# A change to a kernel

A Trainium2 kernel in raw Bass. Each change is traced through the code before it is run; then its result is given, and at the end why.

## The inputs

The reference program's inputs, by name, type and shape:

~~~text
x: float32 [16, 128, 128]
ctx_1024: float32 [16, 77, 128]
L0_attn_Wq: float32 [128, 128]
L0_attn_bq: float32 [128]
L0_attn_Wk: float32 [128, 128]
L0_attn_bk: float32 [128]
L0_attn_Wv: float32 [128, 128]
L0_attn_bv: float32 [128]
L0_attn_Wo: float32 [128, 128]
L0_attn_bo: float32 [128]
L0_attn_rel_table: float32 [129, 8]
L0_xattn_Wq: float32 [128, 1024]
L0_xattn_Wk: float32 [128, 1024]
L0_xattn_Wv: float32 [128, 1024]
L0_xattn_Wo: float32 [1024, 128]
L0_ffn_router_w: float32 [8, 128]
L0_ffn_router_b: float32 [8]
L0_ffn_experts_inter: float32 [7, 128, 512]
L0_ffn_experts_out: float32 [7, 512, 128]
L1_attn_q_w: float32 [128, 128]
L1_attn_k_w: float32 [128, 128]
L1_attn_v_w: float32 [128, 128]
L1_attn_Wq: float32 [16, 16, 8]
L1_attn_Wk: float32 [16, 16, 8]
L1_attn_g_w: float32 [256, 128]
L1_attn_g_b: float32 [256]
L1_attn_base_decay_logits: float32 [16, 16]
L1_attn_out_w: float32 [128, 128]
L1_attn_out_b: float32 [128]
L1_attn_ln_g: float32 [128]
L1_attn_ln_b: float32 [128]
L1_xattn_in_proj_weight: float32 [384, 128]
L1_xattn_in_proj_bias: float32 [384]
L1_xattn_out_proj_weight: float32 [128, 128]
L1_xattn_out_proj_bias: float32 [128]
L1_ffn_w1: float32 [512, 128]
L1_ffn_conv_w: float32 [512, 1, 3]
L1_ffn_conv_b: float32 [512]
L1_ffn_w2: float32 [128, 512]
~~~

## The kernel

This version passes the check below. Parts that the changes do not touch are left out, as marked.

~~~python
from contextlib import ExitStack
import numpy as np
import concourse.bass as bass
from concourse import mybir
F32 = mybir.dt.float32
BF16 = mybir.dt.bfloat16
U32 = mybir.dt.uint32
ALU = mybir.AluOpType
ACT = mybir.ActivationFunctionType
AX = mybir.AxisListType
P = 128
B = 16
C = 77
H = 16
# ... lines 15 to 23 left out
CAP = B * P // (E + 1)
SLOTS = E * CAP
R = 16
# ... lines 27 to 32 stand in the diff
          "a0_bv": P, "a0_bq": 1, "a0_bk": 1, "head8": 4}
PART_K = {"c0_wk": H * XH}
PART_B = {"c0_wv": H * XH, "a0_wo": P, "c0_wq": H * XH, "c0_wo": XC * P, "m_router": E + 1}
PART_L = {"a1_wqs": P, "a1_wk": P, "a1_wks": P, "a1_wv": P, "a1_wg": H * R, "a1_rq": 2 * P, "a1_rk": 2 * P,
          "a1_wo": P, "c1_wq": P, "c1_wk": P, "c1_wv": P, "c1_wo": P, "a1_wq": P}
PART_F = {"f_w1": HID, "f_w2": HC * P}
COLUMNS = {"c1_bq": 1, "c1_bk": 1, "a1_gb": 2, "a1_decay": 2}
ROWS = {"a0_bo": P, "m_rb": E + 1, "a1_bo": P, "a1_lng": P, "a1_lnb": P, "c1_bv": P, "c1_bo": P}
CONSTS = {"ident": P, "tri": P, "causal": P, "cos": P, "sin": P, "time": P, "head16": 2,
          "rev": E + 1, "cap": E + 1, "base": E + 1, "trash": 2 * B, "picksel": 4 * C, "onesband": 160, "third": 3}
# ... lines 43 to 71 left out
TAIL1 = {
# ... lines 73 to 109 left out
    "act": ("b_e0:12 b_t2:9 b_t2:10 b_e3:14 b_e3:10 b_t0:14 a_e3:12 b_qlo:10 a_t2:15 a_e0:12 a_qkv:15 a_t2:12 "
# ... lines 111 to 115 left out
            "b_x:15 a_ln:12 b_x:12 b_qlo:13 b_e1:13 a_ln:14 a_v:11 a_e3:13 b_e2:14 b_ln:14 a_e0:15 b_e3:12 "
            "v0:10 v0:15 b_qlo:12 r_a:15 b_ln:8 b_e1:12 b_t2:15 b_x:14 a_v:15 a_e2:15 keys:14 b_t2:13 b_e2:12 "
            "keys:15 a_e1:14 r_a:11 r_a:9 b_e1:10 a_e1:12 b_t2:12 b_ln:12 b_r:9 b_e0:14 a_ln:15 keys:12 a_v:12 "
            "b_t2:11 b_t0:12 b_t0:13 a_e2:12 b_t0:11 a_e2:13 b_e0:11 rel2:15 b_e0:13 b_t0:10 b_e2:11 a_ln:11 "
            "b_r:8").split(),
    "pool": ("rel_fill:14 r_send:5 b_n1:11 r_send:6 r_send:3 b_n0:15 b_n0:13 b_n1:15 r_send:7 r_send:4 r_send:8 "
            "rel_fill:15 b_n0:12 r_send:9 r_send:1 r_send:10 r_send:11 b_n1:13 r_send:12 b_n1:14 r_send:13 "
            "b_n0:14 b_n1:12 r_send:14 b_n0:11 r_send:15 r_send:0 r_send:2").split(),
    "sp": "load_rel:15 store_rel:14 load_rel:14 store_rel:15".split(),
}
ORDER2 = {
    "pe": ("v1 f_turn:-2 e_out:-1 d_qk:1 e_x d_gv:1 f_down:-2 e_q d_rank:1 f_x:-1 e_s f_up:-1 e_nm d_s01:1 "
            "e_st d_s3:1 e_inj d_v:1 d_out:1 e_v d_x:2").split(),
# ... lines 129 to 135 stand in the diff
    "sp": "f_store:2".split(),
}
BEGUN1 = dict.fromkeys(("a_qkv", "rel", "rel0", "rel1", "rel2", "rel3", "rel_last", "rel_fill"), 2)
BEGUN2 = {**dict.fromkeys(("c_s0", "c_s1", "c_st", "c_ag", "c_ln", "c_norm", "d_x", "d_qk", "d_gv", "d_gates", "d_gate",
                           "d_sig", "d_fade", "d_r0", "d_r1", "d_rope", "d_rank"), 1), "gather": 2}
# ... lines 141 to 153 left out
def decoder(nc, x_in, xT_in, cT_in, w_a, w_k, w_b, w_l, w_f, w_up, w_down, columns, rows, conv, consts, out,
            rel_dram, xg_dram, yg_dram):
    with ExitStack() as ctx:
        def sb(name, shape, dt=F32):
            return ctx.enter_context(nc.sbuf_tensor(name, shape, dt))
        def sem(name):
            return ctx.enter_context(nc.semaphore(name))
        bank = [ctx.enter_context(nc.psum_tensor(f"bank{i}", [P, 512], F32)) for i in range(8)]
# ... lines 162 to 179 left out
        def w(name, a=0, b=None):
            for at, t in ((WA_AT, wa), (WK_AT, wk), (WB_AT, wb), (WL_AT, wl)):
                if name in at:
                    lo, hi = at[name]
                    return t[:, lo + a:(hi if b is None else lo + b)]
        def col(name, i=0):
            return col_sb[:, C_AT[name][0] + i:C_AT[name][0] + i + 1]
        def row(name):
            return row_sb[:, R_AT[name][0]:R_AT[name][1]]
# ... lines 189 to 191 left out
        ident = const("ident")
        picksel = const("picksel").rearrange("p (a j) -> p a j", a=4)
        x_all = sb("x_all", [P, B, P])
        xT_ld = [sb(f"xT_ld{i}", [P, P]) for i in range(4)]
        cT = sb("ctxT", [P, B, C])
        rext = sb("rext", [P, H, M])
        rel = sb("rel", [P, 2, H, P])
        k0 = sb("k0", [P, B, XC, C])
# ... lines 200 to 205 stand in the diff
        pTb = sb("pTb", [P, H, P])
        q0 = sb("q0", [P, XC, P])
# ... lines 208 to 219 left out
        xdT = sb("xdT", [P, P + 2])
# ... lines 221 to 256 left out
        scd = flat0[:, at:at + H * P].rearrange("p (h i) -> p h i", h=H)
# ... lines 258 to 269 left out
        xd = oTb[:, 2, :]
        y2, xb, xb2, xe = (oTb[:, i, :] for i in (3, 4, 5, 6))
        xTd, xTe, oTd, rbe, oTe, qe = oTa[:], xTb[:], xTr[:], rba[:], q[0][:], q[1][:]
        g = [[pTa[:, 3 * k + i, :] for i in range(3)] for k in range(2)]
# ... lines 274 to 280 stand in the diff
        cbrow = sb("cbrow", [32, HID], BF16)
        cbias = scd[0:32, 0:4, :].rearrange("p h t -> p (h t)")
        cpart = scd[0:32, 4:6, :].rearrange("p h t -> p (h t)").bitcast(BF16)
        scol = sb("scol", [P, 8])
        def strip(i):
            return slice(32 * i, 32 * i + 32)
        def half(i):
            return slice(64 * i, 64 * i + 64)
        def heads(v):
            return v.rearrange("p q (a c) -> p q a c", c=40)[:, :, :, 0:DH]
        def by_head(ap):
            return ap.rearrange("p (q a d) -> p q a d", q=4, a=4)
# ... lines 293 to 299 left out
        pre_pool, pre_act, pre_ones = sem("pre_pool"), sem("pre_act"), sem("pre_ones")
# ... lines 301 to 305 left out
        scores, maxed, exped = ({k: sem(f"{k}_{n}") for k in "ab"} for n in ("scores", "maxed", "exped"))
        a_turned, a_pT_act, a_pT_dve = sem("a_turned"), sem("a_pT_act"), sem("a_pT_dve")
        b_even, b_pT_act, b_pT_dve = sem("b_even"), sem("b_pT_act"), sem("b_pT_dve")
        values = {k: sem(f"{k}_values") for k in "abde"}
        recips = {k: sem(f"{k}_recips") for k in "abe"}
        oT_ready = {k: sem(f"{k}_oT_ready") for k in "abde"}
        proj = {k: sem(f"{k}_proj") for k in "abdef"}
        var, inv = ({k: sem(f"{k}_{n}") for k in "abcdDef"} for n in ("var", "inv"))
        normed = {k: sem(f"{k}_normed") for k in "abcDef"}
        xT_ps, xT_ready = ({k: sem(f"{k}_{n}") for k in "abcD"} for n in ("xT_ps", "xT_ready"))
        b_q, b_qlo, b_qhi = sem("b_q"), sem("b_qlo"), sem("b_qhi")
        nm_ps, nm_sb, turned = (sem(n) for n in ("nm_ps", "nm_sb", "turned"))
        v_ps, v_lo, v_hi = sem("v_ps"), sem("v_lo"), sem("v_hi")
# ... lines 319 to 325 left out
        d_qk, d_gv, d_gate0, d_gate1, d_gate, d_faded, d_v, d_rope, d_rank, d_qkd, d_att, d_masked = (sem(n) for n in (
            "d_qk", "d_gv", "d_gate0", "d_gate1", "d_gate", "d_faded", "d_v", "d_rope", "d_rank", "d_qkd", "d_att",
            "d_masked"))
        f_xd, f_xT_ps, f_xT, f_h, f_e, f_e1, f_sig, f_hq, f_hT, f_hT_sb = (sem(n) for n in (
            "f_xd", "f_xT_ps", "f_xT", "f_h", "f_e", "f_e1", "f_sig", "f_hq", "f_hT", "f_hT_sb"))
        def need(eng, s, value):
            if value > 0:
                eng.wait_ge(s, value)
# ... lines 334 to 340 left out
        def _(sp):
# ... lines 342 to 344 left out
            sp.dma_start(cT[:], cT_in).then_inc(ld_keys, 16)
# ... lines 346 to 370 left out
            sp.wait_ge(values["b"], 2 * B)
# ... lines 372 to 390 left out
        @block.gpsimd
        def _(pool):
# ... lines 393 to 406 stand in the diff
                pool.wait_ge(r_mid, 4 * t + 4)
                shape = [P, H, MAX_REL - 1]
# ... lines 409 to 419 left out
            for t in range(0, B, 4):
                G.tensor_tensor(x_all[:, t:t + 4, :], x_all[:, t:t + 4, :],
                                row("a0_bo").unsqueeze(1).broadcast_to([P, 4, P]), ALU.add).then_inc(xb_ready["d"], 1)
            rel_fill(1)
            def b_even_(j):
                def f(t):
                    pool.wait_ge(recips["b"], 2 * t + 1 + j)
                    part = slice(8 * j, 8 * j + 8)
                    G.tensor_tensor(pB[:, part, :], pB[:, part, :], recb[:, part].unsqueeze(2).broadcast_to([P, 8, C]),
                                    ALU.mult).then_inc(b_even, 1)
                return f
            def send(t):
# ... lines 432 to 434 left out
                for k in range(2):
                    G.indirect_dma_start(
                        out=xg_dram, out_offset=bass.IndirectOffsetOnAxis(
                            ap=to_slot[:, 2 * t + k:2 * t + k + 1], axis=0),
                        in_=x_all[:, t, :], in_offset=None).then_inc(st_xg, 16)
# ... lines 440 to 452 left out
            def d_res(t):
# ... lines 454 to 458 left out
                G.tensor_tensor(xb, x_all[:, t, :], row("a1_bo"), ALU.add).then_inc(xb_ready["d"], 1)
                G.tensor_tensor(xb2, x_all[:, t, :], row("a1_lnb"), ALU.add).then_inc(xb_ready["d"], 1)
            def e_res(t):
                pool.wait_ge(normed["D"], t + 1)
                need(pool, var["e"], t)
                G.tensor_tensor(xe, xD[t % 2], row("c1_bo"), ALU.add).then_inc(xb_ready["e"], 1)
            def d_fade(t):
                pool.wait_ge(d_gate, t + 1)
# ... lines 467 to 477 left out
        def _(pe):
            def mm(out_, lhsT, rhs, start=True, stop=True):
                return pe.matmul(out_, lhsT, rhs, start=start, stop=stop)
# ... lines 481 to 494 left out
            def rel_scores(t):
# ... lines 496 to 500 left out
                for i in range(4):
                    mm(bank[i][:], q[t % 3][strip(i), :], w("a0_rel")[strip(i), :]).then_inc(r_s, 1)
            def keys(first, end):
                pe.wait_ge(ld_keys, 32)
                flat = cT[:, :, :].rearrange("p b j -> p (b j)")
                for n in range(first, end):
                    c, (lo, hi) = n // 3, ((0, 6), (6, 11), (11, 16))[n % 3]
                    need(pe, k0_sb, n - 3)
                    mm(bank[4 + n % 4][:, 0:(hi - lo) * C], w("c0_wk", c * P, (c + 1) * P),
                       flat[:, lo * C:hi * C]).then_inc(k0_ps, 1)
# ... lines 511 to 513 left out
            def a_scores(t):
# ... lines 515 to 518 left out
                for i in range(4):
                    mm(bank[i][:], q[t % 3][strip(i), :], kbd[t % 3][strip(i), :, :]).then_inc(scores["a"], 1)
            def a_turn(i):
                def f(t):
                    pe.wait_ge(exped["a"], 4 * t + i + 1)
                    if t + 2 < B:
                        pe.wait_ge(r_mid, 4 * (t + 2) + i + 1)
                    need(pe, oT_ready["a"], t)
                    need(pe, var["a"], t)
                    for a in range(4):
                        last = pe.transpose(bank[i][:, a * P:(a + 1) * P], sc[:, 4 * i + a, :], ident)
                    last.then_inc(a_turned, 1)
# ... lines 531 to 542 left out
            def a_values(t):
# ... lines 544 to 548 left out
                head_sums(bank[0], pTa, P).then_inc(values["a"], 1)
            def a_out(t):
# ... lines 551 to 554 left out
                pe.wait_ge(oT_ready["a"], t + 1)
                mm(bank[1][:, 0:P], oTa[:], w("a0_wo")).then_inc(proj["a"], 1)
            def b_x(t):
# ... lines 558 to 561 left out
                pe.transpose(bank[6][:, 0:P], x1[t % 3][:], ident).then_inc(xT_ps["a"], 1)
            def b_q_(t):
                pe.wait_ge(xT_ready["a"], t + 1)
# ... lines 565 to 568 left out
                for c in range(XC):
                    last = mm(bank[4 + c // 4][:, (c % 4) * P:(c % 4 + 1) * P], w("c0_wq", c * P, (c + 1) * P), xTb[:])
                    if c % 4 == 3:
                        last.then_inc(b_q, 1)
            def b_scores(j):
                def f(t):
                    pe.wait_ge(b_qhi if j else b_qlo, t + 1)
                    if j == 0:
                        need(pe, b_pT_act, 2 * t - 1)
                        need(pe, b_pT_dve, 2 * t - 1)
                    for c in range(4 * j, 4 * j + 4):
                        for i in range(2):
                            last = mm(bank[(4 if j else 6) + i][:, (c % 4) * C:(c % 4 + 1) * C], q0[half(i), c, :],
                                      k0[half(i), t, c, :])
                            if c % 4 == 3:
                                last.then_inc(scores["b"], 1)
                return f
            def b_turn(i):
                def f(t):
                    pe.wait_ge(b_even, 2 * t + 1 + i // 2)
                    if i == 0:
                        pe.wait_ge(v_lo, t + 1)
                        if t + 1 < B:
                            pe.wait_ge(xT_ready["a"], t + 2)
                    if i == 1:
                        need(pe, var["b"], t)
                    if i == 2:
                        pe.wait_ge(v_hi, t + 1)
# ... lines 597 to 613 left out
            def b_values(j):
                def f(t):
                    if t == B - 2 and j == 0:
                        idle(3, 6)
                    pe.wait_ge(b_pT_act, 2 * t + 1 + j)
                    pe.wait_ge(b_pT_dve, 2 * t + 1 + j)
                    if t + 1 < B:
                        pe.wait_ge(maxed["b"], 4 * (t + 1) + 1 + 2 * j)
                    for u in range(2):
                        for v in range(2):
                            for s in range(4):
                                h = 4 * (2 * j + u) + s
                                last = mm(bank[4 if j else 6][strip(s), (2 * u + v) * P:(2 * u + v + 1) * P],
                                          v0[0:C, h, 32 * v:32 * v + 32], pTb[0:C, at_key(h), :])
                    last.then_inc(values["b"], 1)
                return f
            def b_out(t):
                for c in range(XC):
                    if c % 4 == 0:
                        pe.wait_ge(oT_ready["b"], 2 * t + 1 + c // 4)
                    last = mm(bank[7][:, 0:P], oTb[:, c, :], w("c0_wo", c * P, (c + 1) * P), start=(c == 0),
                              stop=(c == XC - 1))
                last.then_inc(proj["b"], 1)
            def v0_(t):
# ... lines 638 to 640 left out
                for i in range(2):
                    pe.wait_ge(maxed["b"], 4 * t + 1 + 2 * i)
                    need(pe, oT_ready["b"], 2 * (t - 1) + 1 + i)
                    mm(bank[4 if i else 6][0:C, :], cT[:, t, :], w("c0_wv", i * 512, (i + 1) * 512)).then_inc(v_ps, 1)
            def b_r(t):
# ... lines 646 to 654 left out
                pe.transpose(bank[5][:, 0:P], x_all[:, t, :], ident).then_inc(xT_ps["b"], 1)
            def b_lg(t):
                if t == B - 2:
                    idle(3, 3)
                pe.wait_ge(xT_ready["b"], t + 1)
# ... lines 660 to 689 left out
            rel_last(1)
            rel_scores(1)
# ... lines 692 to 698 stand in the diff
                "b_x": b_x, "b_q": b_q_, "b_s0": b_scores(0), "b_s1": b_scores(1), **{f"b_t{i}": b_turn(i) for i in range(4)},
                "b_v0": b_values(0), "b_v1": b_values(1), "b_out": b_out,
                "v0": v0_, "b_r": b_r, "b_lg": b_lg, "r_rank": rank}, BEGUN1, UNTIL1, TAIL1["pe"])
            pe.wait_ge(ld_wl, 16)
            flat = cT[:, :, :].rearrange("p b j -> p (b j)")
            for i, (lo, hi) in enumerate(((0, 6), (6, 11), (11, 16))):
                mm(bank[i][:, 0:(hi - lo) * C], w("c1_wk"), flat[:, lo * C:hi * C]).then_inc(k0_ps, 1)
# ... lines 706 to 724 left out
            def m_down_(n):
# ... lines 726 to 732 left out
                    last = mm(bank[7 if n % 2 else 3][:, 0:P], hid[n % 4][:, c, :],
                              w2e[:, (n % E * HC + c) * P:(n % E * HC + c + 1) * P], start=(c == 0), stop=(c == HC - 1))
# ... lines 735 to 742 stand in the diff
                for i, name in enumerate(("a1_wq", "a1_wk", "a1_wqs", "a1_wks")):
                    last = mm(bank[1][:, i * P:(i + 1) * P], w(name), xTd)
# ... lines 745 to 756 stand in the diff
                                  qk[:, i, :])
                last.then_inc(d_rank, 1)
            def d_s01(t):
# ... lines 760 to 762 left out
                pe.wait_ge(d_v, t + 1)
                for c in range(2):
                    for i, b in enumerate((1, 2, 0)):
                        last = mm(bank[b][:, c * 2 * P:(c + 1) * 2 * P], kd[strip(i), c, :], qd[strip(i), c, :, :])
                        if c:
                            last.then_inc(d_att, 1)
            def d_s3(t):
                if t == 0:
                    idle(6, 1)
                pe.wait_ge(d_masked, 4 * t + 1)
                for c in range(2):
                    last = mm(bank[1][:, c * 2 * P:(c + 1) * 2 * P], kd[strip(3), c, :], qd[strip(3), c, :, :])
                last.then_inc(d_att, 1)
            def d_values(t):
                if t == 0:
                    idle(6, 1)
                pe.wait_ge(d_masked, 4 * t + 4)
                for a in range(4):
# ... lines 781 to 787 stand in the diff
                pe.wait_ge(oT_ready["d"], t + 1)
# ... lines 789 to 813 stand in the diff
                           start=(a == 0), stop=False)
            def e_inj(t):
                less_max(bank[3:7], turned)
            def e_values(t):
                if t == B - 1:
                    idle(1, 4)
                pe.wait_ge(exped["b"], 4 * (B + t) + 4)
                head_products(bank[3], ve[t % 2], pTe, C)
# ... lines 822 to 839 stand in the diff
                last.then_inc(f_h, 1)
            def f_turn(t):
# ... lines 842 to 844 left out
                for c in range(HC):
                    last = pe.transpose(bank[7][:, c * P:(c + 1) * P], ftmp[:, c * P:(c + 1) * P], ident)
                last.then_inc(f_hT, 1)
            def f_down(t):
# ... lines 849 to 852 left out
                last.then_inc(proj["f"], 1)
# ... lines 854 to 874 left out
        def _(act):
            A = nc.scalar
            A.dma_start(wk, w_k).then_inc(ld_keys, 16)
            A.dma_start(k_sb[:], consts).then_inc(ld_c, 16)
            A.dma_start(col_sb[:], columns).then_inc(ld_c, 16)
            A.dma_start(x_all[:], x_in).then_inc(ld_x, 16)
            A.dma_start(wb[:], w_b).then_inc(ld_wb, 16)
# ... lines 882 to 888 left out
            def a_q_(t):
                act.wait_ge(a_qkv, t + 1)
                A.activation(q[t % 3][:], bank[2][:, 0:P], ACT.Identity, bias=w("a0_bq")).then_inc(a_q, 1)
            def rel_mid(i):
                def f(t):
                    if i == 0:
                        need(act, st_rel, 16 * t)
                    act.wait_ge(r_s, 4 * t + i + 1)
                    A.activation(rext[:, 4 * i:4 * i + 4, MAX_REL - 1:MAX_REL - 1 + P],
                                 bank[i][:].rearrange("p (a r) -> p a r", a=4), ACT.Copy).then_inc(r_mid, 1)
                return f
            def key_chunk(n):
# ... lines 901 to 903 left out
                A.activation(k0[:, lo:hi, c, :], bank[4 + n % 4][:, 0:(hi - lo) * C].rearrange(
                    "p (b j) -> p b j", j=C), ACT.Copy, scale=XH ** -0.5).then_inc(k0_sb, 1)
# ... lines 906 to 909 left out
            def a_exp(i):
                def f(t):
                    act.wait_ge(maxed["a"], 4 * t + i + 1)
                    for h in range(4 * i, 4 * i + 4):
                        last = A.activation(sc[:, h, :], sc[:, h, :], ACT.Exp, bias=nmxa[:, h:h + 1])
                    last.then_inc(exped["a"], 1)
                return f
            def a_turn(i):
                def f(t):
                    act.wait_ge(a_turned, 4 * t + i + 1)
                    need(act, values["a"], t)
                    A.activation(pTa[:, 4 * i:4 * i + 4, :], bank[i][:].rearrange("p (a i) -> p a i", a=4), ACT.Copy
                                 ).then_inc(a_pT_act, 1)
                return f
            def head_recips(k, b, dst):
                def f(t):
                    act.wait_ge(values[k], t + 1)
                    step(A.activation(dst, bank[b][:, P:2 * P], ACT.Ln))
                    A.activation(dst, dst, ACT.Exp, scale=-1.0).then_inc(recips[k], 1)
                return f
            def deviation(k):
                def f(t):
                    act.wait_ge(var[k], t + 1)
                    step(A.activation(lnv[k][:], mv[k][:, 1:2], ACT.Ln, bias=eps[:]))
                    A.activation(rstd[k][:], lnv[k][:], ACT.Exp, scale=-0.5).then_inc(inv[k], 1)
                return f
            def copy_T(came, b, dst, ready, lo=0, base=0):
                def f(t):
                    act.wait_ge(came, base + t + 1)
                    A.activation(dst, bank[b][:, lo:lo + P], ACT.Copy).then_inc(ready, 1)
                return f
            def b_qlo_(t):
                act.wait_ge(b_q, 2 * t + 1)
                A.activation(q0[:, 0:4, :], bank[4][:].rearrange("p (c i) -> p c i", c=4), ACT.Copy).then_inc(b_qlo, 1)
            def exp_T(i, b, dst, base=0):
                def f(t):
                    act.wait_ge(turned, 4 * (base + t) + i + 1)
                    A.activation(dst[0:C, 4 * i:4 * i + 4, :], bank[b][0:C, :].rearrange("p (a i) -> p a i", a=4),
                                 ACT.Exp).then_inc(exped["b"], 1)
                return f
            def b_exp(i):
                def f(t):
                    act.wait_ge(maxed["b"], 4 * t + i + 1)
                    part = pB[:, 4 * i:4 * i + 4, :]
                    A.activation(part, part, ACT.Exp).then_inc(exped["b"], 1)
                return f
            def b_turn(i):
                def f(t):
                    act.wait_ge(turned, 4 * t + i + 1)
                    need(act, values["b"], 2 * (t - 1) + 1 + i // 2)
                    A.activation(pTb[0:C, 4 * i:4 * i + 4, :], bank[(6, 7, 4, 5)[i]][0:C, :].rearrange(
                        "p (a i) -> p a i", a=4), ACT.Copy).then_inc(b_pT_act, 1)
                return f
            def v0_(t):
                act.wait_ge(v_ps, 2 * t + 1)
                A.activation(v0[0:C, 0:8, :], bank[6][0:C, :].rearrange("p (h d) -> p h d", d=XH), ACT.Copy
                             ).then_inc(v_lo, 1)
            def route(t):
# ... lines 968 to 971 left out
                A.activation(lg[:, lo:hi, :], lg[:, lo:hi, :], ACT.Exp).then_inc(r_exp, 1)
# ... lines 973 to 981 left out
                rel_mid(i)(1)
            for n in range(14, 18):
# ... lines 984 to 990 stand in the diff
                "a_t0": a_turn(0), "a_t2": a_turn(2), "a_v": head_recips("a", 0, rba[:]), "a_ln": deviation("a"),
                "b_x": copy_T(xT_ps["a"], 6, xTb[:], xT_ready["a"]), "b_qlo": b_qlo_,
                **{f"b_e{i}": b_exp(i) for i in range(4)},
                "b_t0": b_turn(0), "b_t2": b_turn(2), "b_ln": deviation("b"), "v0": v0_,
                "b_r": copy_T(xT_ps["b"], 5, xTr[:], xT_ready["b"]), "r_a": route}, BEGUN1, UNTIL1, TAIL1["act"])
            dlo = C_AT["a1_decay"][0]
            step(A.activation(loglam[:], col_sb[:, dlo:dlo + 2], ACT.Exp, scale=-1.0))
            step(A.activation(nloglam[:], loglam[:], ACT.Ln, bias=1.0))
            step(A.activation(loglam[:], nloglam[:], ACT.Copy, scale=-1.0))
            act.wait_ge(oT_ready["b"], 2 * B)
            for c in range(2):
                A.activation(dq[:, c, :], const("time"), ACT.Exp, scale=loglam[:, c:c + 1])
                last = A.activation(dk[:, c, :], const("time"), ACT.Exp, scale=nloglam[:, c:c + 1])
# ... lines 1004 to 1008 left out
            def m_hid(n):
                act.wait_ge(m_up, n + 1)
                need(act, m_down, n - 3)
                A.activation(hid[n % 4], bank[4 + n % 3][:].rearrange("p (c n) -> p c n", c=HC), ACT.Relu
                             ).then_inc(m_hid_act, 1)
            def m_y(n):
                act.wait_ge(m_down, n + 1)
                A.activation(yg[:, n, :], bank[3][:, 0:P], ACT.Copy).then_inc(m_y_act, 1)
            def d_gates(t):
                act.wait_ge(d_gv, t + 1)
                need(act, d_qkd, 2 * t)
                for c in range(2):
# ... lines 1021 to 1034 stand in the diff
            def f_sig_(t):
                act.wait_ge(f_e1, t + 1)
                step(A.activation(he, he, ACT.Ln, bias=1.0))
                A.activation(he, he, ACT.Exp, scale=-1.0).then_inc(f_sig, 1)
# ... lines 1039 to 1045 stand in the diff
            for n in range(0, 2 * E, 2):
                if n + 2 < 2 * E:
                    m_hid(n + 2)
                if n == 12:
                    c_ln(0)
                    d_x(0)
                m_y(n)
            d_gates(0)
# ... lines 1054 to 1064 stand in the diff
            V = nc.vector
            steps = [0]
            def mark(ins):
# ... lines 1068 to 1075 left out
            def keep(name, t, ins):
                done[name, t] = mark(ins)
# ... lines 1078 to 1080 left out
            dve.wait_ge(pre_pool, 3)
# ... lines 1082 to 1094 left out
            def a_max(j):
                def f(t):
                    if j == 0:
                        dve.wait_ge(ld_rel[t % 2], 32 * (t // 2 + 1))
                    part = [slice(4 * i, 4 * i + 4) for i in (2 * j, 2 * j + 1)]
                    for i in range(2):
                        dve.wait_ge(scores["a"], 4 * t + 2 * j + i + 1)
                        added = mark(V.tensor_tensor(sc[:, part[i], :], bank[2 * j + i][:].rearrange(
                            "p (a j) -> p a j", a=4), rel[:, t % 2, part[i], :], ALU.add))
                    for i in range(2):
                        after(added - 1 + i)
                        V.tensor_reduce(nmxa[:, part[i]], sc[:, part[i], :], AX.X, ALU.max, negate=True
                                        ).then_inc(maxed["a"], 1)
                return f
            def a_turn(i):
                def f(t):
                    dve.wait_ge(a_turned, 4 * t + i + 1)
                    need(dve, values["a"], t)
                    V.tensor_copy(pTa[:, 4 * i:4 * i + 4, :], bank[i][:].rearrange("p (a i) -> p a i", a=4)
                                  ).then_inc(a_pT_dve, 1)
                return f
            def divide(k, b, rec, dst):
                def f(t):
                    dve.wait_ge(recips[k], t + 1)
                    V.tensor_tensor(dst, bank[b][:, 0:P], rec, ALU.mult).then_inc(oT_ready[k], 1)
                return f
            def stats_(k):
                def f(t):
                    past(f"{k}_add", t)
                    keep(f"{k}_st", t, V.bn_stats(stats[k][:], y[k.lower()][:]))
                return f
            def moments(k):
                def f(t):
# ... lines 1128 to 1138 stand in the diff
                    dve.wait_ge(inv[k], t + 1)
                    V.tensor_scalar(dst(t), y[k][:], mv[k][:, 0:1], rstd[k][:, 0:1], ALU.subtract, ALU.mult
                                    ).then_inc(ready, 1)
                return f
            def a_norm(t):
                need(dve, var["b"], t - 2)
                norm("a", lambda t: x1[t % 3][:], normed["a"])(t)
# ... lines 1146 to 1154 stand in the diff
            def b_max(i):
                def f(t):
                    dve.wait_ge(scores["b"], 4 * t + i + 1)
                    keep(f"b_m{i}", t, V.tensor_reduce(
                        nmxb[:, 4 * i:4 * i + 4], bank[(6, 7, 4, 5)[i]][:, 0:4 * C].rearrange("p (a j) -> p a j", a=4),
                        AX.X, ALU.max, negate=True))
                return f
            def b_less(i):
                def f(t):
                    past(f"b_m{i}", t)
                    need(dve, turned, 4 * (t - 1) + i + 1)
                    V.tensor_tensor(pB[:, 4 * i:4 * i + 4, :], bank[(6, 7, 4, 5)[i]][:, 0:4 * C].rearrange(
                        "p (a j) -> p a j", a=4), nmxb[:, 4 * i:4 * i + 4].unsqueeze(2).broadcast_to([P, 4, C]), ALU.add
                        ).then_inc(maxed["b"], 1)
                return f
            def b_sum(j):
                def f(t):
                    dve.wait_ge(exped["b"], 4 * t + 2 + 2 * j)
                    keep(f"b_sum{j}", t, V.tensor_reduce(sumb[:, 8 * j:8 * j + 8], pB[:, 8 * j:8 * j + 8, :], AX.X, ALU.add))
                return f
            def b_recips(j):
                def f(t):
                    past(f"b_sum{j}", t)
                    need(dve, b_even, 2 * (t - 1) + 1 + j)
                    V.reciprocal(recb[:, 8 * j:8 * j + 8], sumb[:, 8 * j:8 * j + 8]).then_inc(recips["b"], 1)
                return f
            def b_turn(i):
                def f(t):
                    dve.wait_ge(turned, 4 * t + i + 1)
                    need(dve, values["b"], 2 * (t - 1) + 1 + i // 2)
                    V.tensor_copy(pTb[0:C, 4 * i:4 * i + 4, :], bank[(6, 7, 4, 5)[i]][0:C, :].rearrange(
                        "p (a i) -> p a i", a=4)).then_inc(b_pT_dve, 1)
                return f
            def b_out(j):
                def f(t):
                    dve.wait_ge(values["b"], 2 * t + j + 1)
                    V.tensor_copy(oTb[:, 4 * j:4 * j + 4, :], bank[4 if j else 6][:].rearrange(
                        "p (c i) -> p c i", c=4)).then_inc(oT_ready["b"], 1)
                return f
            def v0_(t):
                dve.wait_ge(v_ps, 2 * t + 2)
                V.tensor_copy(v0[0:C, 8:16, :], bank[4][0:C, :].rearrange("p (h d) -> p h d", d=XH)).then_inc(v_hi, 1)
            def b_lg(t):
                dve.wait_ge(logits, t + 1)
                V.tensor_tensor(lg[:, t, :], bank[5][:, P:P + E + 1], row("m_rb"), ALU.add).then_inc(lg_sb, 1)
# ... lines 1200 to 1213 left out
            def r_soft(t):
                if t not in BATCH_AT:
                    return
                lo, hi, n, nth = batch(t)
                part, rows_ = slice(lo, hi), slice(0, n)
                dve.wait_ge(r_exp, nth)
# ... lines 1220 to 1222 left out
            def r_pick_(k):
                def f(t):
                    if t not in BATCH_AT:
                        return
                    lo, hi, n, nth = batch(t)
# ... lines 1228 to 1242 left out
            def r_both(t):
                if t not in BATCH_AT:
                    return
                lo, hi, n, nth = batch(t)
# ... lines 1247 to 1252 left out
            def r_count(t):
                if t not in BATCH_AT:
                    return
                lo, hi, n, nth = batch(t)
                if nth == len(BATCHES):
                    return
                dve.wait_ge(r_pick, nth)
                step(V.tensor_reduce(r_u8[:], picked[:, lo:hi, :].rearrange("p s e -> p e s"), AX.X, ALU.add))
                V.tensor_tensor(cum[:, nth, :], cum[:, nth - 1, :], r_u8[:], ALU.add).then_inc(r_cum, 1)
            def r_rows(t):
                if t not in BATCH_AT:
                    return
                lo, hi, n, nth = batch(t)
# ... lines 1266 to 1268 left out
                dve.wait_ge(r_rank, nth)
                dve.wait_ge(r_pick, nth)
# ... lines 1271 to 1273 left out
                at = mark(V.tensor_tensor(r_slot[:, rows_, :], ranks, each("base"), ALU.add))
# ... lines 1275 to 1281 left out
            def r_slots_(t):
                if t not in BATCH_AT:
                    return
                lo, hi, n, nth = batch(t)
# ... lines 1286 to 1295 left out
            def r_pass(t):
                if t not in BATCH_AT:
                    return
                lo, hi, n, nth = batch(t)
                part = slice(lo, hi)
                dve.wait_ge(r_slots, 2 * nth - 1)
# ... lines 1302 to 1312 left out
            V.tensor_tensor(rext[:, :, MAX_REL - 1 + P:M], rl[:].unsqueeze(2).broadcast_to([P, H, MAX_REL]),
                            ones[:, 0:1].unsqueeze(2).broadcast_to([P, H, MAX_REL]), ALU.mult).then_inc(r_right, 1)
# ... lines 1315 to 1321 stand in the diff
            run(ORDER1["dve"], {
                "a_qkv": a_kv_, "rel_last": rel_last, "a_m0": a_max(0), "a_m1": a_max(1), "a_t1": a_turn(1),
                "a_t3": a_turn(3), "a_div": divide("a", 0, rba[:], oTa[:]),
                "a_add": add("a", 1, lambda t: x_all[:, t, :]), "a_st": stats_("a"), "a_ag": moments("a"), "a_ln": a_norm,
# ... lines 1326 to 1330 left out
                "b_norm": norm("b", lambda t: x_all[:, t, :], normed["b"]), "v0": v0_, "b_lg": b_lg,
# ... lines 1332 to 1398 left out
                def f(t):
                    dve.wait_ge(d_qk, t + 1)
                    need(dve, d_rope, t)
                    dst, table = ((t1, "cos"), (t2, "sin"))[i]
                    keep(f"d_r{i}", t, V.tensor_tensor(dst, bank[1][:, i * 2 * P:(i + 1) * 2 * P].rearrange(
                        "p (a t) -> p a t", a=2), const(table).unsqueeze(1).broadcast_to([P, 2, P]), ALU.mult))
# ... lines 1405 to 1417 left out
            def d_mask(i):
                def f(t):
                    dve.wait_ge(d_att, 4 * t + i + 1)
                    V.tensor_tensor(scd[:, 4 * i:4 * i + 4, :], bank[(1, 2, 0, 1)[i]][:].rearrange(
                        "p (a t) -> p a t", a=4), const("causal").unsqueeze(1).broadcast_to([P, 4, P]), ALU.mult
                        ).then_inc(d_masked, 1)
# ... lines 1424 to 1427 left out
            def d_n0(t):
                dve.wait_ge(inv["d"], t + 1)
                keep("d_n0", t, V.scalar_tensor_tensor(out=y2, in0=y["d"][:], scalar=mv["d"][:, 0:1], in1=row("a1_lng"),
                                                       op0=ALU.subtract, op1=ALU.mult))
            def d_n1(t):
                past("d_n0", t)
                keep("D_add", t, V.scalar_tensor_tensor(out=y["d"][:], in0=y2, scalar=rstd["d"][:, 0:1], in1=xb2,
                                                        op0=ALU.mult, op1=ALU.add))
            def d_norm(t):
                dve.wait_ge(inv["D"], t + 1)
                V.tensor_scalar(xD[t % 2], y["d"][:], mv["D"][:, 0:1], rstd["D"][:, 0:1], ALU.subtract, ALU.mult
# ... lines 1439 to 1448 stand in the diff
                    if i == 0:
                        if k == "f_i":
# ... lines 1451 to 1469 left out
            def f_i4(t):
                past("f_i3", t)
                V.tensor_scalar(xd, xd, ROUND, scol[:, 1:2], ALU.subtract, ALU.mult).then_inc(f_xd, 1)
# ... lines 1473 to 1481 left out
            def f_down(t):
                dve.wait_ge(proj["f"], t + 1)
# ... lines 1484 to 1523 left out
            d_gate_(0)
            run(ORDER2["dve"], {
# ... lines 1526 to 1532 stand in the diff
                "f_norm": f_norm, **{f"{k}_st": stats_(k) for k in "cdDef"}, **{f"{k}_ag": moments(k) for k in "cdDef"}}, BEGUN2)
def tables():
# ... lines 1535 to 1540 left out
    row = np.arange(2 * B)
    band = np.arange(160)
    parts = {
        "ident": p == t,
# ... lines 1545 to 1631 left out
~~~

## The check

Each version is built for the chip and then run in the instruction-level simulator with its race detector on. The run must end, and the outputs must be finite and agree with the reference within bounds. A version can fail by a data race, a semaphore race, a deadlock, NaN or inf, wrong values, a read of memory that it has not written, or a refusal by the build. The simulator fills memory that was never written with NaN and refuses most reads of bytes that still belong to an earlier tile. The race detector takes semaphore waits and drains, with what follows from them, as order. Queue order serves between TensorE's matmuls and transposes, except in the row-tile case below; on another engine it does not order a compute instruction's write after an earlier compute instruction's read, whatever the distance. It also counts as data races, when nothing orders them, two engines on one PSUM bank and 32-partition quadrant, reads included; two matmuls from different row tiles of one tiling mode into one bank and quadrant; and two Pool instructions in which different Q7 cores both read or both write the same 16 partitions, the cores being counted from each operand's start partition. A wait on an engine's compute instruction covers its earlier compute instructions. Most reads of SBUF or PSUM bytes last written under another tensor's name are refused, padding included.

## Change 1, to the kernel above

~~~diff
--- before.py
+++ after.py
@@ -27,6 +27,7 @@
 MID = P // 2
 EPS = 1e-5
 EXP_MAX = 1e18
+V1 = 320
 ROUND = 1.5 * 2.0 ** 23
 QMAX = 127.0
 PART_A = {"a0_wq": P, "a0_wk": P, "a0_wv": P, "a0_rel": 4 * P, "a0_rel_last": H,
@@ -129,7 +130,7 @@
     "dve": ("f_clamp:-1 d_m2:1 d_m3:1 f_silu:-1 c_s0:2 f_q0:-1 c_s1:2 c_st:2 c_ag:2 f_q1:-1 d_add:1 f_q2:-1 "
             "d_st:1 d_ag:1 c_norm:2 f_q3:-1 f_q4:-1 d_n0:1 d_n1:1 D_st:1 D_ag:1 e_div v1:1 d_norm:1 e_add e_st "
             "e_ag d_r1:2 e_norm d_r0:2 f_i0 d_rope:2 f_i1 f_add:-1 f_i2 f_st:-1 f_i3 f_ag:-1 f_i4 f_norm:-1 "
-            "d_gate:2 d_q:2 e_m0:1 e_m1:1 e_m2:1 e_m3:1 d_k:2 d_m0:2 d_m1:2").split(),
+            "d_gate:2 d_q:2 e_m1:1 e_m2:1 e_m3:1 e_m0:1 d_k:2 d_m0:2 d_m1:2").split(),
     "act": ("e_e2 d_v:1 e_e3 c_ln:2 d_ln:1 e_v d_x:2 d_ln2:1 f_turn:-1 e_ln e_x:1 d_gates:2 e_q:1 f_ln:-1 f_x "
             "d_sig:2 e_nm:1 f_exp f_sig e_e0:1 e_e1:1").split(),
     "pool": "gather:2 e_res d_res:2 d_fade:2".split(),
@@ -200,6 +201,7 @@
         q = [sb(f"qa{i}", [P, P]) for i in range(3)]
         kbd = [sb(f"kbd{i}", [P, 4, P]) for i in range(3)]
         va = [sb(f"va{i}", [P, 4, 160]) for i in range(3)]
+        vd = [va[2], sb("vd1", [P, 4, 160])]
         rl = sb("rl", [P, H])
         sc = sb("sc", [P, H, P])
         pTa = sb("pTa", [P, H, P])
@@ -274,7 +276,7 @@
         pTe = pTb
         dqm = rb[:, 0:4, :].rearrange("p (c a) t -> p c a t", c=2)
         dk, dq = rb[:, 4:6, :], rb[:, 6:8, :]
-        ve, vd = va[0:2], va[2]
+        ve = va[0:2]
         nme, nmTe = nmb, nmT
         xE, xD = x1[0:2], [pTa[:, 6 + i, :] for i in range(2)]
         onesrow = sb("onesrow", [32, P], BF16)
@@ -393,14 +395,14 @@
             G = nc.gpsimd
             G.memset(ones[:], 1.0).then_inc(pre_ones, 1)
             G.memset(eps[:], EPS).then_inc(pre_ones, 1)
-            for t in va:
+            for t in (*va, vd[1]):
                 G.memset(t[:], 0.0).then_inc(pre_pool, 1)
             G.memset(nmb[:], 0.0).then_inc(pre_pool, 1)
             G.memset(cum[:, 0, :], 0.0).then_inc(pre_pool, 1)
             G.memset(xdT[:], 0.0).then_inc(pre_pool, 1)
             G.memset(onesrow[:], 1.0).then_inc(pre_pool, 1)
             G.memset(sc[:], 0.0).then_inc(pre_pool, 1)
-            pool.wait_ge(pre_pool, 8)
+            pool.wait_ge(pre_pool, 9)
             G.dma_start(xg_dram[0:SLOTS].rearrange("(n p) d -> p n d", p=P), sc[:, 0:2 * E, :]).then_inc(st_zero, 16)
             G.dma_start(yg_dram[0:P], sc[:, 0, :]).then_inc(st_zero, 16)
             def rel_fill(t):
@@ -692,7 +694,7 @@
             keys(14, 18)
             pe.wait_ge(ld_c, 48)
             pe.wait_ge(pre_ones, 2)
-            pe.wait_ge(pre_pool, 8)
+            pe.wait_ge(pre_pool, 9)
             run(ORDER1["pe"], {
                 "a_qkv": a_qkv_, "rel": rel_scores, "rel_last": rel_last,
                 "keys": last_keys, "a_s": a_scores, **{f"a_t{i}": a_turn(i) for i in range(4)}, "a_v": a_values, "a_out": a_out,
@@ -735,8 +737,8 @@
                 last.then_inc(m_down, 1)
             def d_x(t):
                 pe.wait_ge(normed["c"], t + 1)
-                need(pe, var["d"], t)
-                pe.transpose(bank[0][:, 0:P], x_all[:, t, :], ident).then_inc(xT_ps["c"], 1)
+                need(pe, d_masked, 4 * t - 2)
+                pe.transpose(bank[2][:, 3 * P:4 * P], x_all[:, t, :], ident).then_inc(xT_ps["c"], 1)
             def d_qk_(t):
                 pe.wait_ge(xT_ready["c"], t + 1)
                 need(pe, d_masked, 4 * t)
@@ -745,12 +747,12 @@
                 last.then_inc(d_qk, 1)
             def d_gv_(t):
                 pe.wait_ge(xT_ready["c"], t + 1)
-                need(pe, oT_ready["d"], t)
                 mm(bank[2][:, 0:P], w("a1_wg", 0, P), xTd)
                 mm(bank[2][:, P:2 * P], w("a1_wg", P, 2 * P), xTd)
                 mm(bank[2][:, 2 * P:3 * P], xTd, w("a1_wv")).then_inc(d_gv, 1)
             def d_rank_(t):
                 pe.wait_ge(d_rope, t + 1)
+                need(pe, var["d"], t)
                 for i, name in enumerate(("a1_rq", "a1_rk")):
                     for c in range(2):
                         last = mm(bank[0][:, (2 * i + c) * P:(2 * i + c + 1) * P], w(name, c * P, (c + 1) * P),
@@ -781,7 +783,8 @@
                     for s in range(4):
                         h = 4 * s + a
                         c, i, u = h // 8, h % 8 // 2, h % 2
-                        last = mm(bank[2][strip(s), 0:P], vd[:, s, 32 * a:32 * a + 32], scd[:, 4 * i + 2 * c + u, :],
+                        last = mm(bank[0][strip(s), 2 * P:3 * P], vd[t % 2][:, s, 32 * a:32 * a + 32],
+                                  scd[:, 4 * i + 2 * c + u, :],
                                   start=(a == 0), stop=(a == 3))
                 last.then_inc(values["d"], 1)
             def d_out(t):
@@ -789,25 +792,28 @@
                 mm(bank[0][:, 0:P], oTd, w("a1_wo")).then_inc(proj["d"], 1)
             def e_x(t):
                 pe.wait_ge(normed["D"], t + 1)
-                need(pe, oT_ready["e"], t)
-                pe.transpose(bank[3][:, 0:P], xD[t % 2], ident).then_inc(xT_ps["D"], 1)
+                if t:
+                    pe.wait_ge(exped["b"], 4 * (B + t))
+                pe.transpose(bank[6][:, 0:P], xD[t % 2], ident).then_inc(xT_ps["D"], 1)
             def e_q_(t):
                 if t == B - 1:
                     idle(1, 2)
                 pe.wait_ge(xT_ready["D"], t + 1)
-                mm(bank[3][:, P:2 * P], w("c1_wq"), xTe).then_inc(b_q, 1)
+                mm(bank[6][:, P:2 * P], w("c1_wq"), xTe).then_inc(b_q, 1)
             def e_scores(t):
                 pe.wait_ge(b_qlo, B + t + 1)
-                need(pe, var["e"], t)
-                pe.wait_ge(v_hi, B + t + 1)
-                for i in range(4):
+                for i in (1, 2, 3, 0):
+                    if i == 0:
+                        need(pe, var["e"], t)
                     mm(bank[3 + i][:, 0:4 * C], qe[strip(i), :], k1bd[strip(i), :, t * C:(t + 1) * C]
                        ).then_inc(scores["b"], 1)
             def e_nm(t):
                 pe.wait_ge(maxed["b"], 4 * (B + t) + 4)
-                pe.transpose(bank[6][:, 3 * P:4 * P], nme[:], ident).then_inc(nm_ps, 1)
+                pe.transpose(bank[5][:, 3 * P:4 * P], nme[:], ident).then_inc(nm_ps, 1)
             def e_turn(t):
                 pe.wait_ge(nm_sb, t + 1)
+                pe.wait_ge(v_hi, B + t + 1)
+                need(pe, f_xT, t)
                 for a in range(4):
                     for i in range(4):
                         mm(bank[3 + i][0:C, a * P:(a + 1) * P], k1bd[strip(i), a, t * C:(t + 1) * C], qe[strip(i), :],
@@ -822,18 +828,18 @@
                 head_sums(bank[3], pTe, C).then_inc(values["e"], 1)
             def e_out(t):
                 pe.wait_ge(oT_ready["e"], t + 1)
-                mm(bank[4][:, 0:P], oTe, w("c1_wo")).then_inc(proj["e"], 1)
+                mm(bank[3][:, 2 * P:3 * P], oTe, w("c1_wo")).then_inc(proj["e"], 1)
             def v1(t):
                 pe.wait_ge(exped["b"], 4 * (B + t))
-                mm(bank[5][0:C, 0:P], cT[:, t, :], w("c1_wv")).then_inc(v_ps, 1)
+                mm(bank[6][0:C, V1:V1 + P], cT[:, t, :], w("c1_wv")).then_inc(v_ps, 1)
             def f_x(t):
                 if t >= B - 2:
                     idle(1, 6 if t == B - 1 else 2)
                 pe.wait_ge(f_xd, t + 1)
-                need(pe, var["f"], t)
-                pe.transpose(bank[7][:, 0:P], xd, ident).then_inc(f_xT_ps, 1)
+                pe.transpose(bank[4][:, 3 * P:4 * P], xd, ident).then_inc(f_xT_ps, 1)
             def f_up(t):
                 pe.wait_ge(f_xT, t + 1)
+                need(pe, var["f"], t)
                 mm(bank[7][:], onesrow[:], cbrow[:], stop=False)
                 for i in range(3):
                     last = mm(bank[7][:], xdT[:, i:i + P], wconv[:, i, :], start=False, stop=(i == 2))
@@ -984,7 +990,7 @@
                 key_chunk(n)
             act.wait_ge(ld_c, 48)
             act.wait_ge(pre_ones, 2)
-            act.wait_ge(pre_pool, 8)
+            act.wait_ge(pre_pool, 9)
             run(ORDER1["act"], {
                 "keys": last_keys,
                 "a_qkv": a_q_, **{f"rel{i}": rel_mid(i) for i in range(4)}, **{f"a_e{i}": a_exp(i) for i in range(4)},
@@ -1021,14 +1027,15 @@
                     last = A.activation(eg[:, c, :], bank[2][:, c * P:(c + 1) * P], ACT.Exp, bias=ngb[:, c:c + 1],
                                         scale=-1.0)
                 last.then_inc(d_gate0, 1)
-                A.activation(heads(vd), by_head(bank[2][:, 2 * P:3 * P]), ACT.Copy).then_inc(d_v, 1)
+                need(act, values["d"], t - 1)
+                A.activation(heads(vd[t % 2][:]), by_head(bank[2][:, 2 * P:3 * P]), ACT.Copy).then_inc(d_v, 1)
             def d_sig(t):
                 act.wait_ge(d_gate1, t + 1)
                 step(A.activation(eg, eg, ACT.Ln, bias=1.0))
                 A.activation(eg, eg, ACT.Exp, scale=-1.0).then_inc(d_gate, 1)
             def e_q_(t):
                 act.wait_ge(b_q, 2 * B + t + 1)
-                A.activation(qe, bank[3][:, P:2 * P], ACT.Identity, bias=col("c1_bq")).then_inc(b_qlo, 1)
+                A.activation(qe, bank[6][:, P:2 * P], ACT.Identity, bias=col("c1_bq")).then_inc(b_qlo, 1)
             def f_exp(t):
                 act.wait_ge(f_h, t + 1)
                 A.activation(he, bank[7][:], ACT.Exp, scale=-1.0).then_inc(f_e, 1)
@@ -1039,7 +1046,7 @@
             def f_turn(t):
                 act.wait_ge(f_hT, t + 1)
                 A.activation(hqT, bank[7][:], ACT.Copy, bias=-ROUND).then_inc(f_hT_sb, 1)
-            c_ln, d_x = deviation("c"), copy_T(xT_ps["c"], 0, xTd, xT_ready["c"])
+            c_ln, d_x = deviation("c"), copy_T(xT_ps["c"], 2, xTd, xT_ready["c"], 3 * P)
             m_turn(0)
             m_turn(2)
             m_hid(0)
@@ -1054,11 +1061,11 @@
             d_sig(0)
             run(ORDER2["act"], {
                 "c_ln": c_ln, "d_x": d_x, "d_gates": d_gates,
-                "d_sig": d_sig, "d_v": copy_T(values["d"], 2, oTd, oT_ready["d"]), "d_ln": deviation("d"),
-                "d_ln2": deviation("D"), "e_x": copy_T(xT_ps["D"], 3, xTe, xT_ready["D"]), "e_q": e_q_,
-                "e_nm": copy_T(nm_ps, 6, nmTe[:], nm_sb, 3 * P),
+                "d_sig": d_sig, "d_v": copy_T(values["d"], 0, oTd, oT_ready["d"], 2 * P), "d_ln": deviation("d"),
+                "d_ln2": deviation("D"), "e_x": copy_T(xT_ps["D"], 6, xTe, xT_ready["D"]), "e_q": e_q_,
+                "e_nm": copy_T(nm_ps, 5, nmTe[:], nm_sb, 3 * P),
                 **{f"e_e{i}": exp_T(i, 3 + i, pTe, B) for i in range(4)}, "e_v": head_recips("e", 3, rbe),
-                "e_ln": deviation("e"), "f_x": copy_T(f_xT_ps, 7, xdT[:, 1:P + 1], f_xT), "f_exp": f_exp,
+                "e_ln": deviation("e"), "f_x": copy_T(f_xT_ps, 4, xdT[:, 1:P + 1], f_xT, 3 * P), "f_exp": f_exp,
                 "f_sig": f_sig_, "f_turn": f_turn, "f_ln": deviation("f")}, BEGUN2)
         @block.vector
         def _(dve):
@@ -1128,11 +1135,11 @@
                     past(f"{k}_st", t)
                     V.bn_aggr(mv[k][:], stats[k][:]).then_inc(var[k], 1)
                 return f
-            def add(k, b, other):
+            def add(k, b, other, lo=0):
                 def f(t):
                     dve.wait_ge(proj[k], t + 1)
                     need(dve, normed["D" if k == "d" else k], t)
-                    keep(f"{k}_add", t, V.tensor_tensor(y[k][:], bank[b][:, 0:P], other(t), ALU.add))
+                    keep(f"{k}_add", t, V.tensor_tensor(y[k][:], bank[b][:, lo:lo + P], other(t), ALU.add))
                 return f
             def norm(k, dst, ready):
                 def f(t):
@@ -1146,9 +1153,9 @@
             def b_qhi_(t):
                 dve.wait_ge(b_q, 2 * t + 2)
                 V.tensor_copy(q0[:, 4:8, :], bank[5][:].rearrange("p (c i) -> p c i", c=4)).then_inc(b_qhi, 1)
-            def row_max(i, b, base=0):
-                def f(t):
-                    dve.wait_ge(scores["b"], 4 * (base + t) + i + 1)
+            def row_max(i, nth, b, base=0):
+                def f(t):
+                    dve.wait_ge(scores["b"], 4 * (base + t) + nth + 1)
                     V.tensor_reduce(nmb[:, 32 * i:32 * i + 4], bank[b][:, 0:4 * C].rearrange("p (a j) -> p a j", a=4),
                                     AX.X, ALU.max, negate=True).then_inc(maxed["b"], 1)
                 return f
@@ -1315,7 +1322,7 @@
             a_kv_(1)
             rel_last(1)
             dve.wait_ge(ld_c, 48)
-            dve.wait_ge(pre_pool, 8)
+            dve.wait_ge(pre_pool, 9)
             V.tensor_scalar(ngb[:], col_sb[:, C_AT["a1_gb"][0]:C_AT["a1_gb"][1]], -1.0, None, ALU.mult)
             dve.wait_ge(xb_ready["d"], 4)
             dve.wait_ge(st_zero, 32)
@@ -1439,10 +1446,10 @@
                                 ).then_inc(normed["D"], 1)
             def e_out(t):
                 dve.wait_ge(xb_ready["e"], t + 1)
-                add("e", 4, lambda t: xe)(t)
+                add("e", 3, lambda t: xe, 2 * P)(t)
             def v1(t):
                 dve.wait_ge(v_ps, 2 * B + t + 1)
-                V.tensor_tensor(heads(ve[t % 2][:])[0:C], by_head(bank[5][0:C, 0:P]), by_head(row("c1_bv")[0:C, :]),
+                V.tensor_tensor(heads(ve[t % 2][:])[0:C], by_head(bank[6][0:C, V1:V1 + P]), by_head(row("c1_bv")[0:C, :]),
                                 ALU.add).then_inc(v_hi, 1)
             def amount(k, c0, i):
                 def f(t):
@@ -1526,7 +1533,7 @@
                 "c_s0": c_s0, "c_s1": c_s1, "c_norm": c_norm, "d_gate": d_gate_, "f_clamp": f_clamp,
                 "d_r0": d_turned(0), "d_r1": d_turned(1), "d_rope": d_rope_, "d_q": d_queries, "d_k": d_keys,
                 **{f"d_m{i}": d_mask(i) for i in range(4)}, "d_add": d_out, "d_n0": d_n0, "d_n1": d_n1, "d_norm": d_norm,
-                **{f"e_m{i}": row_max(i, 3 + i, B) for i in range(4)}, "e_div": divide("e", 3, rbe, oTe), "e_add": e_out,
+                **{f"e_m{i}": row_max(i, (i - 1) % 4, 3 + i, B) for i in range(4)}, "e_div": divide("e", 3, rbe, oTe), "e_add": e_out,
                 "e_norm": norm("e", lambda t: xE[t % 2][:], normed["e"]), "v1": v1,
                 **{f"f_i{i}": amount("f_i", 0, i) for i in range(3)}, "f_i3": f_i3, "f_i4": f_i4, "f_silu": f_silu,
                 **{f"f_q{i}": amount("f_q", 3, i) for i in range(3)}, "f_q3": f_q3, "f_q4": f_q4, "f_add": f_down,
~~~

### Trace

1. Hunks in order.
 - `V1 = 320` is a column offset.
 - DVE order: `e_m0:1` moves behind `e_m1 e_m2 e_m3`.
 - `vd` becomes two tiles, `va[2]` and a new `vd1` (2560 bytes per partition). `pre_pool` totals go from 8 to 9.
 - `d_x` moves from bank0 to bank2, columns 384:512, and waits on `d_masked`. `d_gv` loses its `oT_ready["d"]` wait. `d_rank` gains `var["d"]`.
 - `d_values` goes to bank0, columns 256:384.
 - `e_x` and `e_q` move to bank6. `e_scores` runs 1, 2, 3, 0 with a late `var["e"]` wait and without `v_hi`. `e_nm` moves to bank5. `e_turn` gains `v_hi` and `f_xT`.
 - `e_out` goes to bank3, columns 256:384, and `v1` to bank6, columns 320:448.
 - `f_x` goes to bank4, columns 384:512. `f_up` takes over the `var["f"]` wait.
 - The ACT and DVE readers follow these banks, `add` gains `lo`, and `row_max` gains `nth`.

2. `pre_pool` and `vd1`. The memsets are three `va`, `vd1`, `nmb`, `cum`, `xdT`, `onesrow` and `sc`, which makes 9. The early `dve.wait_ge(pre_pool, 3)` still means the three `va` tiles, because `vd[1]` is fourth. PE passes `pre_pool` 9 before it reads the gaps of `vd1`, and the values go through `heads(...)` on ACT. The SBUF total cannot be formed from the printed lines; the growth is 2.5 KiB.

3. Is `vd[t % 2]` free when ACT writes it? `need(act, values["d"], t - 1)`: for t=2 the wait is 1, so `d_values(0)` is done. For t=15 it is 14, so `d_values(13)` is done. From t=2 on the previous user of the slot is t-2, so the write is ordered.

4. Bank2. In trip n, PE runs `d_v:1`, `d_out:1`, ..., `d_x:2`. `d_x(t)` waits `d_masked >= 4t-2`, which is masks 0 and 1 of t-1, and mask 1 is the DVE reader of bank2. For t=1 the value is 2. The ACT gate reads of t-1 precede `d_v`, on which `d_s01(t-1)` waits. `d_gv(t)` waits `xT_ready["c"]`, so ACT has finished its copy. The old `oT_ready` wait guarded the values in bank2, and they have moved away. For `d_x(0)` the earlier users of bank2 stand in lines left out.

5. Bank0. `d_values(t)` waits `d_masked >= 4t+4`, so mask 2 has left bank0. `d_out(t)` waits `oT_ready["d"]`, which is ACT's copy out of columns 256:384. `d_rank(t)` waits `var["d"] >= t`, which follows `d_add(t-1)` reading columns 0:128. The four strips of `d_values` are column tiles on different quadrants. Every access here has a wait.

6. Bank6. PE trip n runs `v1(n)`, `e_x(n)`, `e_q(n)`, `e_s(n)`. `v1(n)` waits `exped["b"] >= 4(B+n)`, so exp 3 of n-1 has left the bank. Can `e_x(n)` write while DVE `v1(n)` reads columns 320:448? `e_x` waits `normed["D"] >= n+1`, and the DVE order has `v1:1 d_norm:1`, so that wait covers the read. `e_q` waits ACT's transpose copy, and `e_s` waits ACT's `b_qlo`. Dropping `v_hi` from `e_s` is harmless for bank6, and `e_turn` has it back before the values are needed.

7. Score numbering. PE increments for banks 4, 5, 6, 3, and `(i - 1) % 4` gives 0, 1, 2 for i=1, 2, 3, and 3 for i=0. DVE runs e_m1, e_m2, e_m3, e_m0, so each wait matches its matmul. Bank3 is guarded by `need(pe, var["e"], t)` immediately before i=0, behind `e_add(t-1)`.

8. Bank3 and bank5. `e_out` writes bank3, columns 256:384, after `oT_ready["e"]`; that comes from DVE's divide, which in turn waited for ACT's reciprocals. `e_nm` writes bank5 after all four maxima. `e_turn` waits `nm_sb`, so ACT has finished reading. These are ordered.

9. Bank4 now has `f_x` as a guest. The PE order is `... f_x:-1 e_s f_up:-1 e_nm d_s01:1 e_st ...`. In trip n=1:
 - `f_x(0)` waits `f_xd >= 1`, transposes into `bank[4][:, 3*P:4*P]` and increments `f_xT_ps`.
 - `e_s(1)` waits `b_qlo >= B+2`, and its first matmul (i=1) writes `bank[4][:, 0:308]`.
 - `f_up(0)` then waits `f_xT >= 1`.
 
 The ACT reader is `copy_T(f_xT_ps, 4, xdT[:, 1:P + 1], f_xT, 3 * P)`: it waits `f_xT_ps >= 1`, reads bank4 on all 128 partitions, then increments `f_xT`.

10. Does `b_qlo` cover that read? The ACT order in one trip is `... e_x:1 d_gates:2 e_q:1 f_ln:-1 f_x ...`. ACT trip 0 performs `e_q(1)` and only afterwards `f_x(0)`. So `b_qlo = B+2` is posted by an instruction ahead of the read and says nothing about it.

11. Does another wait cover it? Between `f_x(0)` and the i=1 matmul, `e_scores` holds only the `b_qlo` wait. `need(pe, var["e"], t)` applies at i=0, after bank4, and it is a DVE count of `e_ag(0)`, which does not wait on `f_xT`. `need(pe, f_xT, t)` stands in `e_turn`, after the score matmuls; `f_up(0)` has already made that wait by then. So PE's write to bank4 and ACT's read of bank4 are unordered. The columns are disjoint, but the Trainium skill's page on PSUM states that collisions go by bank and 32-partition quadrant, not by address.

12. The same gap reaches DVE. `e_m1(1)` waits `scores["b"]` and reads bank4, columns 0:308, with nothing behind ACT's `f_x(0)`. Two readers on one bank and quadrant also count. A middle trip is the same: n=8 has `f_x(7)`, then `e_s(8)`, with ACT `e_q(8)` before `f_x(7)`. The last score trip, n=15, has `f_x(14)` against `e_s(15)`; `idle` stands before the transpose and orders nothing on ACT.

13. Is the transpose itself safe against older readers? `f_x(n-1)` follows `e_v(n-1)`, which waited for all exps of n-1, so bank4 was free. The fault is only on the side of `e_s`.

14. Deadlock: `f_up(n-1)` needs `var["f"] >= n-1`, from `f_ag(n-2)` in DVE trip n-1, fed by `f_down(n-2)` earlier on PE. `e_turn(n)` needs `v_hi` from `v1(n)`, already implied by `e_x(n)`. `d_x` needs masks that DVE runs a trip earlier. No cycle appears.

15. Weighing. Steps 9 to 12 show a bank4 conflict in the first trip where `f_x` and `e_s` meet, and it holds on every schedule because no wait connects the accesses. The left-out users of bank2 before `d_x(0)` and the SBUF total are only open questions. The forecast is a data race on PSUM bank4 between ACT's `f_x` copy and PE's `e_s` matmul, or the DVE maximum after it.

Verdict before the run: it fails with a data race (chance of passing: 5 in 100).

### Result

The version failed with a data race.

~~~text
PsumBankConflict: PSUM bank conflict (core 0): Activation READ(bank4) and the earlier PE WRITE(bank4) both use PSUM bank 4, partitions 0-31, and nothing orders them: the earlier instruction is PE instruction #2723 and engine Activation is only synchronized with PE instructions through #2722.
Prior Instruction I-4723 :  PE Matmult wait:S[b_qlo]>=18 out=[dt.float32@bank4_set:[[512, 128], [1, 308]]] in=[dt.float32@k0_set+315469:[[9856, 32], [1232, 4], [1, 77]], dt.float32@qa1_set+4096:[[128, 32], [1, 128]]] start_tensor_calc=True stop_tensor_calc=True tile_size=(32, 128) tile_position=(32, 0)  update:S[b_scores]++1
Current Instruction I-8300 : ACT Activation wait:S[f_xT_ps]>=1 out=[dt.float32@xdT_set+1:[[130, 128], [1, 128]]] in=[dt.float32@bank4_set+384:[[512, 128], [1, 128]], 0, 1, 0] func=ActivationFunctionType.Copy  update:S[f_xT]++1
~~~

## Trying a fix

Steps 9 to 12 found it. The message's `b_qlo` >= 18 is B+2, so PE writes score i=1 of t=1 into bank4 (#2723), while Activation's `f_xT_ps` >= 1 copy, synchronized only through #2722, reads it. The move of `f_x` to bank4 needs `f_xT` awaited before `e_scores`, not first in `f_up` or `e_turn`.

~~~diff
--- before.py
+++ after.py
@@ -803,4 +803,5 @@
             def e_scores(t):
                 pe.wait_ge(b_qlo, B + t + 1)
+                need(pe, f_xT, t)
                 for i in (1, 2, 3, 0):
                     if i == 0:
~~~

With `f_xT` >= t, ACT's copies 0 to t-1 have left bank4 before the i=1 matmul, and the DVE maximum follows through `scores["b"]`. The transpose `f_x(t-1)` precedes `e_s(t)` on PE; ACT reaches its copy after `f_ln(t-2)`, whose statistics need only earlier PE work, so no cycle appears. No count or space changes. What remains is an earlier bank2 user in left-out lines or another race that the first hid. Chance of passing: 82 in 100.

The patched version passed the check.

The run confirms, in the simulator, that the `f_xT` wait closes the bank4 race and hides no further fault there; the patched version was not run on a chip. The patch cures the fault. It keeps the whole change and gives up the overlap of ACT's copy with the score matmuls, of which i=2, 3 and 0 do not touch bank4. Placing `f_up:-1` before `e_s` in `ORDER2["pe"]` would bring the same wait, but no run tried that. The forecast's "need only earlier PE work" omits DVE's `f_add`, `f_st` and `f_ag`.

## Why change 1 failed

The rule comes from the message and the Trainium skill's page on PSUM: two engines on one bank and quadrant collide, even at disjoint columns. Before the change the transpose lay in `bank[7][:, 0:P]`, whose next PE writer, `f_up`, stood behind `pe.wait_ge(f_xT, t + 1)`. The page measured error status and wrong reads on trn2 when such accesses overlap, so a run on a chip can end with that error or with wrong values. This kernel on a chip: not run.

The trace in hindsight. Steps 9 to 11 decided it, and they hold.

Step 5's "Every access here has a wait" leans on left-out lines, among them the start of `d_s01` and the readers of the rank products. Step 12's remark that `idle` "orders nothing on ACT" does too, since its body is not printed.

Step 12's second pair, DVE's maximum against ACT's read, is ordered in the patched version: the maximum waits for a score matmul that now comes after `f_xT`. The wait in `e_turn` is left with nothing to add. The pass also settles, for the simulator, the doubts about bank2 before `d_x(0)` and about space, since the patch touches neither.

To carry over. When a transpose is moved into free columns of a PSUM bank that another stage uses, check that the next access to the same quadrants of that bank by an engine other than the transpose's reader, be it a write or a read, is ordered after that reader. A semaphore that the reader's engine posted before that read, or a wait placed after the other access, does not cover it.
